# A change to a kernel

A Trainium2 kernel in Tile for eight cores. Each change is traced through the code before it is run; then its result is given, and at the end why.

## The inputs

From the reference program:

~~~python
kernel_name = 'mk_adaln_d1_jaxref_r4_478657'
~~~

The reference program's inputs, by name, type and shape, before any split over the cores:

~~~text
L0_attn_x: bfloat16 [8, 1024, 256]
L0_attn_W_in: bfloat16 [256, 512]
L0_attn_b_in: bfloat16 [512]
L0_attn_conv_w: bfloat16 [256, 1, 4]
L0_attn_conv_b: bfloat16 [256]
L0_attn_W_bc: bfloat16 [256, 32]
L0_attn_b_bc: bfloat16 [32]
L0_attn_W_dt: bfloat16 [256, 256]
L0_attn_b_dt: bfloat16 [256]
L0_attn_A_log: bfloat16 [256, 16]
L0_attn_D: bfloat16 [256]
L0_attn_W_out: bfloat16 [256, 256]
L0_attn_b_out: bfloat16 [256]
L0_attn_ln_g: bfloat16 [256]
L0_attn_ln_b: bfloat16 [256]
L0_ffn_ln_g: bfloat16 [256]
L0_ffn_ln_b: bfloat16 [256]
L0_ffn_aw1: bfloat16 [256, 1024]
L0_ffn_ab1: bfloat16 [1024]
L0_ffn_aw2: bfloat16 [1024, 256]
L0_ffn_ab2: bfloat16 [256]
L0_ffn_gate_w: bfloat16 [256, 6]
L0_ffn_gate_b: bfloat16 [6]
L0_ffn_ew1: bfloat16 [6, 256, 512]
L0_ffn_eb1: bfloat16 [6, 512]
L0_ffn_ew2: bfloat16 [6, 512, 256]
L0_ffn_eb2: bfloat16 [6, 256]
L0_ffn_gens: bfloat16 [4, 256, 256]
L0_ffn_gc_w: bfloat16 [512, 1]
L0_ffn_gc_b: bfloat16 [1]
L0_c: bfloat16 [8, 256]
L0_wmod: bfloat16 [256, 1536]
~~~

## The kernel

This version passes the check below. Parts that the changes do not touch are left out, as marked.

~~~python
import math
import concourse.bass as bass
import concourse.tile as tile
from concourse import masks, mybir
F32 = mybir.dt.float32
FH = mybir.dt.float16
FR = mybir.dt.float32r
BF = mybir.dt.bfloat16
A = mybir.AluOpType
AF = mybir.ActivationFunctionType
PSUM = bass.MemoryType.PSUM
CHUNKS = [256, 384, 256, 128]
LA = 2
GRP = 4
T = 1024
D = 256
E = 6
NS = 16
NG = 4
NQ = NS // NG
EPS = 1e-5
EXPM_SQ = 2
EXPM_Q = 6
def input_shard_spec():
    return {
        "L0_attn_x": (("core_a", "core_b", "hbm"), None, None),
        "L0_c": (("core_a", "core_b", "hbm"), None),
        "L0_ffn_gens": (("core_a", "core_b"), None, None),
    }
def kernel(tc, ins, outs):
    nc = tc.nc
    out = outs[0]
    I = {k[3:]: v for k, v in ins.items()}
    from contextlib import ExitStack
    with ExitStack() as es:
        const = es.enter_context(tc.tile_pool(name="const", bufs=1))
        work = es.enter_context(tc.tile_pool(name="work", bufs=1))
        ps = es.enter_context(tc.tile_pool(name="ps", bufs=1, space=PSUM))
        def ct(shape, dt, name):
            return const.tile(shape, dt, name=name)
        def row_bc(name, n, parts=128, eng=None):
            t = ct([parts, n], BF, "rb_" + name)
            src = I[name]
            ap = src[:] if len(src.shape) == 1 else src[:, :].rearrange("a b -> (a b)")
            (eng or nc.sync).dma_start(out=t[:], in_=ap[None, :].broadcast_to([parts, n]))
            return t
        def col(name, k, parts=128, eng=None):
            t = ct([parts, k], BF, "c_" + name)
            src = I[name]
            ap = src[:] if len(src.shape) == 1 else src[:, :].rearrange("a b -> (a b)")
            (eng or nc.sync).dma_start(out=t[:], in_=ap.rearrange("(k p) -> p k", p=parts))
            return t
        bounds = []
        t0 = 0
# ... lines 55 to 58 left out
        NC = len(CHUNKS)
        S = [dict() for _ in CHUNKS]
        nt0 = CHUNKS[0] // 128
        sched = es.enter_context(tc.manual_schedule())
        xt = ct([128, 8, D], BF, "xt")
        xr = I["attn_x"][0, :, :].rearrange("(j p) d -> p j d", p=128)
        nc.sync.dma_start(out=xt[:, 0:nt0, :], in_=xr[:, 0:nt0, :])
        ccol = ct([128, 2], BF, "ccol")
        nc.sync.dma_start(out=ccol[:], in_=I["c"][0, :].rearrange("(k p) -> p k", p=128))
        w_in = work.tile([128, 2, 2 * D], BF, name="w_in", tag="h2", bufs=1)
        winr = I["attn_W_in"][:, :].rearrange("(k p) m -> p k m", p=128)
        nc.sync.dma_start(out=w_in[:, :, 0:D], in_=winr[:, :, 0:D])
        cwb = work.tile([128, D, 4], BF, name="cwb", tag="he", bufs=3)
        nc.sync.dma_start(
            out=cwb[:].rearrange("p c k -> p (c k)"),
            in_=I["attn_conv_w"][:, :, :].rearrange("c o k -> (c o k)")[None, :].broadcast_to([128, 4 * D]),
        )
        a_log = ct([128, 2, NS], BF, "a_log")
        nc.sync.dma_start(out=a_log[:], in_=I["attn_A_log"][:, :].rearrange("(k p) n -> p k n", p=128))
        wmod = work.tile([128, 2, 6 * D], BF, name="wmod", tag="ha", bufs=2)
        wmr = I["wmod"][:, :].rearrange("(k p) m -> p k m", p=128)
        nc.sync.dma_start(out=wmod[:, :, 0 : 2 * D], in_=wmr[:, :, 0 : 2 * D])
        cw5 = ct([5, D], BF, "cw5")
        cb5 = ct([5, D], BF, "cb5")
        nc.vector.memset(cw5[:], 0.0)
        nc.vector.memset(cb5[:], 0.0)
        with nc.allow_non_contiguous_dma(reason="tiny transposed conv taps"):
            nc.sync.dma_start(out=cw5[0:4, :], in_=I["attn_conv_w"][:, :, :].rearrange("c o k -> (o k) c"))
        nc.sync.dma_start(out=cb5[4:5, :], in_=I["attn_conv_b"][:][None, :])
        bin5 = row_bc("attn_b_in", 2 * D, parts=5)
        w_bc = ct([128, 2, 32], BF, "w_bc")
        nc.sync.dma_start(out=w_bc[:], in_=I["attn_W_bc"][:, :].rearrange("(k p) m -> p k m", p=128))
        b_bc = col("attn_b_bc", 1, parts=32)
        w_dt = ct([128, 2, D], BF, "w_dt")
        nc.sync.dma_start(out=w_dt[:], in_=I["attn_W_dt"][:, :].rearrange("(k p) m -> p k m", p=128))
        b_dt = col("attn_b_dt", 2)
        nc.sync.dma_start(out=xt[:, nt0:8, :], in_=xr[:, nt0:8, :])
        nc.sync.dma_start(out=w_in[:, :, D:], in_=winr[:, :, D:])
        d_col = col("attn_D", 2)
        gens = ct([128, 2, D], BF, "gens")
        epst = ct([128, 1], F32, "epst")
        nc.gpsimd.memset(epst[:], EPS)
        mhalf = ct([128, 1], F32, "mhalf")
        nc.gpsimd.memset(mhalf[:], -0.5)
        mone = ct([128, 1], F32, "mone")
        nc.gpsimd.memset(mone[:], -1.0)
        ebase = ct([128, 1], F32, "ebase")
        nc.gpsimd.memset(ebase[:], math.e)
        wz = work.tile([128, 512], BF, name="wz", tag="mT", bufs=1)
        nc.vector.memset(wz[:], 0.0)
        def warm(n):
            p = ps.tile([128, 512], F32, name="warm", tag="moe0", bufs=1)
            for i in range(n):
                nc.tensor.matmul(p[:], wz[:, 0:128], wz[:], start=True, stop=True)
        idf = ct([128, 128], F32, "idf")
        masks.make_identity(nc, idf[:])
        idb = ct([128, 128], BF, "idb")
        nc.gpsimd.tensor_copy(idb[:], idf[:])
        ones = ct([1, 512], BF, "ones")
        nc.gpsimd.memset(ones[:], 1.0)
        ind5 = ct([5, 516], BF, "ind5")
        nc.gpsimd.memset(ind5[:], 1.0)
        nc.gpsimd.affine_select(
            out=ind5[:], in_=ind5[:], compare_op=A.is_ge, fill=0.0, base=-3, pattern=[[1, 516]], channel_multiplier=1
        )
        n1T = ct([128, 2, 4 + T], BF, "n1T")
        nc.gpsimd.memset(n1T[:, :, 0:4], 0.0)
        hlast = ct([128, 2, NQ, NG], BF, "hlast")
        def mm(shape, dt=F32, name="mm"):
            return ps.tile(shape, dt, name=name, tag="mm", bufs=2)
        def w_(shape, dt, name, bufs=1):
            return work.tile(shape, dt, name=name, tag=name, bufs=bufs)
        def rstd_of(mv, nt, name):
            rs = w_([128, nt], F32, "rs_" + name, 4 if name == "1" else 1)
            nc.gpsimd.tensor_tensor(rs[:], mv[:, :, 1], epst[:].broadcast_to([128, nt]), A.add)
            nc.gpsimd.tensor_tensor(rs[:], rs[:], mhalf[:].broadcast_to([128, nt]), A.pow)
            return rs
        def stats(src, nt, name):
            st = w_([128, nt, 6], F32, "st_" + name)
            mv = w_([128, nt, 2], F32, "mv_" + name, 4 if name == "1" else 1)
            for j in range(nt):
                nc.vector.bn_stats(st[:, j], src[j])
            for j in range(nt):
                nc.vector.bn_aggr(mv[:, j], st[:, j])
            return mv
        sc = ct([128, 2], BF, "sc")
        nc.scalar.activation(sc[:], ccol[:], AF.Silu)
        an = ct([128, 2, NS], F32, "an")
        nc.scalar.activation(an[:], a_log[:], AF.Exp)
        sil = ct([128, 1], BF, "sil")
        nc.scalar.activation(sil[:], sc[:, 0:1], AF.Silu)
        warm(11)
        modc = mm([128, 4], name="modc")
        for i in range(4):
            for k in range(2):
                nc.tensor.matmul(
                    modc[:, i : i + 1], wmod[:, k, i * 128 : (i + 1) * 128], sc[:, k : k + 1],
                    start=(k == 0), stop=(k == 1),
                )
        mc = ct([128, 4], F32, "mc")
        wk = work.tile([128, 4, 2, D], BF, name="wk", tag="wb", bufs=1)
        bias5 = ct([5, D], BF, "bias5")
        F0 = {}
        def front_ln(ci):
            t0, tn = bounds[ci]
            nt = tn // 128
            j0 = t0 // 128
            mv = stats([xt[:, j0 + j, :] for j in range(nt)], nt, "1")
            F0[ci] = (mv, rstd_of(mv, nt, "1"))
        def front_n1(ci):
            t0, tn = bounds[ci]
            nt = tn // 128
            j0 = t0 // 128
            mv, rs = F0[ci]
            n1 = w_([128, nt, D], BF, "n1")
            for j in range(nt):
                nc.vector.tensor_scalar(
                    n1[:, j], xt[:, j0 + j], mv[:, j, 0:1], rs[:, j : j + 1], A.subtract, A.mult
                )
            pt = mm([128, 2, tn], BF, name="ptr")
            for j in range(nt):
                for k in range(2):
                    nc.tensor.transpose(pt[:, k, j * 128 : (j + 1) * 128], n1[:, j, k * 128 : (k + 1) * 128], idb[:])
            F0[ci] = pt
        def front_h(ci):
            t0, tn = bounds[ci]
            pt = F0[ci]
            for k in range(2):
                nc.vector.tensor_scalar(
                    n1T[:, k, 4 + t0 : 4 + t0 + tn], pt[:, k], mc[:, 2 + k : 3 + k], mc[:, k : k + 1], A.mult, A.add
                )
        def front_conv_mm(ci, tags=(None, None)):
            t0, tn = bounds[ci]
            s = S[ci]
            s["pc"] = []
            for cti in range(2):
                if tags[cti] is None:
                    p = mm([128, tn], name="pconv")
                else:
                    p = ps.tile([128, tn], F32, name="pconv", tag=tags[cti], bufs=2 if tags[cti] == "hid" else 1)
                cs = slice(cti * 128, (cti + 1) * 128)
                for k in range(2):
                    for tap in range(4):
                        o = 4 + t0 - 3 + tap
                        nc.tensor.matmul(
                            p[:], wk[:, tap, k, cs], n1T[:, k, o : o + tn], start=(tap == 0 and k == 0), stop=False
                        )
                nc.tensor.matmul(p[:], bias5[:, cs], ind5[:, min(t0, 4) : min(t0, 4) + tn], start=False, stop=True)
                s["pc"].append(p)
        def front_silu(ci):
            t0, tn = bounds[ci]
            s = S[ci]
            xc = ct([128, 2, tn], BF, f"xc{ci}")
            for cti in range(2):
                nc.scalar.activation(xc[:, cti], s["pc"][cti][:], AF.Silu)
            s["xc"] = xc
        def front_bc(ci):
            t0, tn = bounds[ci]
            s = S[ci]
            p = mm([32, tn], name="pbc")
            for k in range(2):
                nc.tensor.matmul(p[:], w_bc[:, k], s["xc"][:, k], start=(k == 0), stop=(k == 1))
            s["pbc"] = p
        def front_bc2(ci):
            t0, tn = bounds[ci]
            s = S[ci]
            p = s["pbc"]
            bc = w_([32, tn], BF, "bc")
            nc.vector.tensor_scalar(bc[:], p[:], b_bc[:, 0:1], None, A.add)
            bcd = nc.dram_tensor(f"bcd{ci}", [32, tn], BF)
            nc.sync.dma_start(out=bcd[:, :], in_=bc[:])
            s["bcd"] = bcd
        def front_gate(ci):
            t0, tn = bounds[ci]
            s = S[ci]
            sg = ct([128, 2, tn], BF, f"sg{ci}")
            for cti in range(2):
                p = mm([128, tn], name="pgate")
                cs = slice(D + cti * 128, D + (cti + 1) * 128)
                nc.tensor.matmul(p[:], bin5[0:1, cs], ones[:, 0:tn], start=True, stop=False)
                for k in range(2):
                    nc.tensor.matmul(p[:], w_in[:, k, cs], n1T[:, k, 4 + t0 : 4 + t0 + tn], start=False, stop=(k == 1))
                nc.scalar.activation(sg[:, cti], p[:], AF.Silu)
            s["sg"] = sg
        def front_dt(ci):
            t0, tn = bounds[ci]
            s = S[ci]
            xc = s["xc"]
            dt_ = ct([128, 2, tn], F32, f"dt{ci}")
            for cti in range(2):
                p = mm([128, tn], name="pdt")
                for k in range(2):
                    nc.tensor.matmul(
                        p[:], w_dt[:, k, cti * 128 : (cti + 1) * 128], xc[:, k], start=(k == 0), stop=(k == 1)
                    )
                nc.scalar.activation(dt_[:, cti], p[:], AF.Softplus, bias=b_dt[:, cti : cti + 1])
            s["dt"] = dt_
        def front_u(ci, ueng):
            t0, tn = bounds[ci]
            s = S[ci]
            u = ct([128, 2, tn], BF, f"u{ci}")
            for cti in range(2):
                ueng.tensor_tensor(u[:, cti], s["dt"][:, cti], s["xc"][:, cti], A.mult)
            s["u"] = u
        U = [(ci, nq, cti) for ci in range(NC) for nq in range(NQ) for cti in range(2)]
        UD = [dict() for _ in U]
        NU = len(U)
        def bcload(gi):
            ci, nq, cti = U[gi]
            t0, tn = bounds[ci]
            b = w_([128, 2, NG, tn], BF, "BC", 3)
            for q in range(2):
                r0 = q * 16 + nq * NG
                nc.sync.dma_start(
                    out=b[:, q].rearrange("p n t -> p (n t)"),
                    in_=S[ci]["bcd"][r0 : r0 + NG, :]
                    .rearrange("n t -> (n t)")[None, :]
                    .broadcast_to([128, NG * tn]),
                )
            UD[gi]["BC"] = UD[gi + 1]["BC"] = b
        def exps(gi):
            ci, nq, cti = U[gi]
            t0, tn = bounds[ci]
            dA = w_([128, NG, tn + 2], FH, "dA", 2 * GRP)
            nc.vector.memset(dA[:, :, 0:2], 0.0)
            for n in range(NG):
                nn = nq * NG + n
                nc.scalar.activation(dA[:, n, 2:], S[ci]["dt"][:, cti], AF.Exp, scale=an[:, cti, nn : nn + 1])
            UD[gi]["dA"] = dA
        def ubmul(gi, eng, half=None):
            ci, nq, cti = U[gi]
            t0, tn = bounds[ci]
            BC = UD[gi]["BC"]
            if half in (None, 0):
                uB = w_([128, NG, tn + 2], BF, "uB", 4)
                UD[gi]["uB"] = uB
                if ci == 0:
                    nc.gpsimd.memset(uB[:, :, 0:2], 0.0)
                else:
                    nc.gpsimd.memset(uB[:, :, 0:1], 0.0)
                    nc.gpsimd.tensor_copy(uB[:, :, 1], hlast[:, cti, nq])
            uB = UD[gi]["uB"]
            ns = slice(0, NG) if half is None else slice(half * NG // 2, (half + 1) * NG // 2)
            nn = NG if half is None else NG // 2
            eng.tensor_tensor(
                uB[:, ns, 2:], BC[:, 0, ns], S[ci]["u"][:, cti][:, None, :].broadcast_to([128, nn, tn]), A.mult
            )
        def scan(gi):
            ci, nq, cti = U[gi]
            t0, tn = bounds[ci]
            h = w_([128, NG, tn + 2], BF, "h", 2)
            d = UD[gi]
            nc.vector.tensor_tensor_scan(
                h[:].rearrange("p n t -> p (n t)"),
                d["dA"][:].rearrange("p n t -> p (n t)"),
                d["uB"][:].rearrange("p n t -> p (n t)"),
# ... lines 315 to 319 left out
        def carry(gi):
            ci, nq, cti = U[gi]
            if ci + 1 < NC:
                nc.gpsimd.tensor_copy(hlast[:, cti, nq], UD[gi]["h"][:, :, CHUNKS[ci] + 1])
        def gmul(gi):
            d = UD[gi]
            nc.vector.tensor_tensor(d["uB"][:, :, 2:], d["h"][:, :, 2:], d["BC"][:, 1], A.mult)
        def ysum(gi):
            ci, nq, cti = U[gi]
            t0, tn = bounds[ci]
            s = S[ci]
            if nq == 0:
                p = ps.tile([128, tn], F32, name="py", tag="py", bufs=2)
                s.setdefault("py", []).append(p)
                nc.tensor.matmul(p[:], diagd[:, cti], s["xc"][:, cti], start=True, stop=False)
            p = s["py"][cti]
            for n in range(NG):
                nc.tensor.matmul(
                    p[:], idb[:], UD[gi]["uB"][:, n, 2:], start=False, stop=(nq == NQ - 1 and n == NG - 1)
                )
            UD[gi].clear()
        W = {}
        def late_loads():
            nc.sync.dma_start(out=gens[:], in_=I["ffn_gens"][0, :, :].rearrange("(k p) m -> p k m", p=128))
            nc.sync.dma_start(out=wmod[:, :, 2 * D :], in_=wmr[:, :, 2 * D :])
            W["w_out"] = ct([128, 2, D], BF, "w_out")
            nc.sync.dma_start(out=W["w_out"][:], in_=I["attn_W_out"][:, :].rearrange("(k p) m -> p k m", p=128))
            W["b_out"] = row_bc("attn_b_out", D, parts=1)
            W["alng"] = row_bc("attn_ln_g", D)
            W["alnb"] = row_bc("attn_ln_b", D)
            W["flng"] = col("ffn_ln_g", 2)
            W["flnb"] = col("ffn_ln_b", 2)
            W["gate_w"] = ct([128, 2, E], BF, "gate_w")
            nc.sync.dma_start(out=W["gate_w"][:], in_=I["ffn_gate_w"][:, :].rearrange("(k p) m -> p k m", p=128))
            W["gate_b"] = row_bc("ffn_gate_b", E, parts=1)
            W["ab1"] = col("ffn_ab1", 8)
            W["eb1"] = ct([128, 24], BF, "eb1")
            nc.sync.dma_start(out=W["eb1"][:], in_=I["ffn_eb1"][:, :].rearrange("e (k p) -> p (e k)", p=128))
            W["ab2"] = row_bc("ffn_ab2", D, parts=1)
            W["gcr"] = row_bc("ffn_gc_w", 2 * D)
            W["gcb"] = row_bc("ffn_gc_b", 1, parts=1)
            W["eb2"] = ct([E, D], BF, "eb2")
            nc.sync.dma_start(out=W["eb2"][:], in_=I["ffn_eb2"][:, :])
            W["aw2"] = ct([128, 8, D], BF, "aw2")
            nc.sync.dma_start(out=W["aw2"][:], in_=I["ffn_aw2"][:, :].rearrange("(k p) m -> p k m", p=128))
        def late_loads2():
            W["aw1"] = ct([128, 2, 4 * D], BF, "aw1")
            nc.sync.dma_start(out=W["aw1"][:], in_=I["ffn_aw1"][:, :].rearrange("(k p) m -> p k m", p=128))
            W["ew1"] = ct([128, E, 2, 512], BF, "ew1")
            W["ew2"] = ct([128, E, 4, D], BF, "ew2")
            for e in range(E):
                nc.sync.dma_start(
                    out=W["ew1"][:, e], in_=I["ffn_ew1"][e, :, :].rearrange("(k p) m -> p k m", p=128)
                )
        def late_loads3():
            for e in range(E):
                nc.sync.dma_start(
                    out=W["ew2"][:, e], in_=I["ffn_ew2"][e, :, :].rearrange("(k p) m -> p k m", p=128)
                )
        P = {}
        modr = ct([128, 6, D], BF, "modr")
        screp = ct([128, 2, 128], BF, "screp")
        def prep_mod(i):
            if i == 1:
                nc.vector.tensor_copy(screp[:], sc[:, :, None].broadcast_to([128, 2, 128]))
            p = mm([128, 512], name="modp")
            for k in range(2):
                nc.tensor.matmul(
                    p[:], screp[:, k], wmod[:, k, i * 512 : (i + 1) * 512], start=(k == 0), stop=(k == 1)
                )
            P[f"modp{i}"] = p
        def prep_mod2(i):
                p = P.pop(f"modp{i}")
                nc.vector.tensor_copy(modr[:, 2 * i : 2 * i + 2, :].rearrange("p a b -> p (a b)"), p[:])
        def clampsign(row, name):
            pos = ct([128, D], BF, name + "_p")
            sgn = w_([128, D], BF, "cl_s")
            nc.vector.tensor_scalar(sgn[:], row, 0.0, 2.0, A.is_ge, A.mult)
            nc.vector.tensor_scalar(sgn[:], sgn[:], -1.0, None, A.add)
            nc.vector.tensor_tensor(pos[:], row, sgn[:], A.mult)
            nc.vector.tensor_scalar(pos[:], pos[:], 0.25, None, A.max)
            nc.vector.tensor_tensor(pos[:], pos[:], sgn[:], A.mult)
            return pos
        def prep_tail():
            ga = clampsign(modr[:, 2], "ga")
            gb = clampsign(modr[:, 5], "gb")
            gag = ct([128, D], BF, "gag")
            gab = ct([128, D], BF, "gab")
            nc.vector.tensor_tensor(gag[:], ga[:], W["alng"][:], A.mult)
            nc.vector.tensor_tensor(gab[:], ga[:], W["alnb"][:], A.mult)
            cb1 = ct([128, D], BF, "cb1")
            nc.vector.tensor_scalar(cb1[:], modr[:, 4], 1.0, None, A.add)
            fl = ct([128, 4], F32, "fl")
            nc.vector.tensor_copy(fl[:, 0:2], W["flng"][:])
            nc.vector.tensor_copy(fl[:, 2:4], W["flnb"][:])
            P.update(gag=gag, gab=gab, cb1=cb1, gb=gb, fl=fl)
        def prep_z(part):
            if part == 0:
                P["vz"] = ct([128, 8], F32, "vz")
                P["junk"] = ct([128, D], BF, "junk")
            vz, junk = P["vz"], P["junk"]
            aw2, gcr = W["aw2"], W["gcr"]
            for m in range(4 * part, 4 * part + 4):
                nc.vector.tensor_tensor_reduce(
                    junk[:], aw2[:, m], gcr[:, 0:D], 1.0, 0.0, A.mult, A.add, vz[:, m : m + 1]
                )
            if part == 0:
                return
            vzb = ct([128, 8], BF, "vzb")
            nc.vector.tensor_copy(vzb[:], vz[:])
            zb = ct([1, 1], F32, "zb")
            nc.vector.tensor_tensor_reduce(junk[0:1, :], W["ab2"][:], gcr[0:1, 0:D], 1.0, 0.0, A.mult, A.add, zb[:])
            zbb = ct([1, 1], BF, "zbb")
            nc.vector.tensor_tensor(zbb[:], zb[:], W["gcb"][:], A.add)
            ab2g = ct([1, D], BF, "ab2g")
            nc.vector.tensor_tensor(ab2g[:], W["ab2"][:], P["gb"][0:1, :], A.mult)
            P.update(vzb=vzb, zbb=zbb, ab2g=ab2g)
        def prep_aw2(half):
            aw2 = W["aw2"]
            hs = slice(half * 2, half * 2 + 2)
            nc.gpsimd.tensor_tensor(aw2[:, hs], aw2[:, hs], P["gb"][:, None, :].broadcast_to([128, 2, D]), A.mult)
        def expm():
            exbuf = work.tile([128, 8, 2, D], FR, name="exbuf", tag="every", bufs=1)
# ... lines 443 to 445 left out
            idr = work.tile([128, 128], FR, name="idr", tag="tmp", bufs=2)
# ... lines 447 to 449 left out
            top = work.tile([128, 128], F32, name="etop", tag="tmp", bufs=2)
# ... lines 451 to 454 left out
            def transp(src, ident):
                p = mm([128, 2, D], name="ptr32")
                for i in range(2):
                    for k in range(2):
                        nc.tensor.matmul(
                            p[:, i, k * 128 : (k + 1) * 128], src[:, k, i * 128 : (i + 1) * 128], ident,
                            start=True, stop=True,
                        )
                return p
            def prod(lT, r, diag=None):
                p = mm([128, 2, D], name="pprod")
                for i in range(2):
                    for k in range(2):
                        nc.tensor.matmul(
                            p[:, i], lT[:, k, i * 128 : (i + 1) * 128], r[:, k], start=(k == 0),
                            stop=(k == 1 and diag is None),
                        )
                    if diag is not None:
                        nc.tensor.matmul(
                            p[:, i, i * 128 : (i + 1) * 128], idr[:], diag, start=False, stop=True
                        )
                return p
            p = transp(gens, idb[:])
            cT = cf[2 * EXPM_Q - 1] * sB
            nc.vector.tensor_scalar(X, gens[:], cT, None, A.mult)
# ... lines 480 to 496 left out
            for sidx in range(EXPM_SQ):
                last = sidx == EXPM_SQ - 1
                if last:
# ... lines 500 to 502 left out
                    )
                else:
                    Yn, YT = Y, cbuf
                p = prod(XT, X)
# ... lines 507 to 511 left out
                X, XT = Yn, YT
            ev = work.tile([128, 8, 4 * D], BF, name="ev", tag="every", bufs=1)
# ... lines 514 to 521 left out
            def E_(i, tr):
                return ev[:, 2 * i, (2 * D if tr else 0) : (4 * D if tr else 2 * D)].rearrange(
                    "p (k d) -> p k d", k=2
                )
            V = E_(3, False)
            for i in (2, 1, 0):
# ... lines 528 to 531 left out
                V = Vn
# ... lines 533 to 539 left out
            rg = ct([128, 2, D], BF, "rg")
            nc.vector.tensor_tensor(rg[:], V[:], P["gb"][:, None, :].broadcast_to([128, 2, D]), A.mult)
            P.update(rzb=rzb, rg=rg)
        def ln_steps(ci):
# ... lines 544 to 546 left out
            s = S[ci]
            bcx = lambda r: r[:, None, :].broadcast_to([128, nt, D])
            xb = xt[:, j0 : j0 + nt]
            def l0():
                y2 = work.tile([128, 2, tn], BF, name="y2", tag="mT", bufs=1)
                for cti in range(2):
                    nc.vector.tensor_tensor(y2[:, cti], s["py"][cti][:], s["sg"][:, cti], A.mult)
                s["y2"] = y2
                nc.gpsimd.tensor_tensor(xb, xb, bcx(P["gab"]), A.add)
            def l1():
                y2 = s["y2"]
                s["pr"] = []
                for jp in range((nt + 1) // 2):
                    js = list(range(jp * 2, min(nt, jp * 2 + 2)))
                    pr = mm([128, 2, D], name="pr")
                    for jj, j in enumerate(js):
                        ts = slice(j * 128, (j + 1) * 128)
# ... lines 564 to 566 left out
                        for k in range(2):
                            nc.tensor.matmul(
                                pr[:, jj, k * 128 : (k + 1) * 128],
                                n1T[:, k, 4 + t0 + j * 128 : 4 + t0 + (j + 1) * 128],
                                idb[:],
                                start=False,
                                stop=(k == 1),
                            )
                        s["pr"].append(pr[:, jj])
            def l2():
                s["mv2"] = stats(s["pr"], nt, "2")
                s["rs2"] = rstd_of(s["mv2"], nt, "2")
            def l3():
                n2 = w_([128, nt, D], BF, "n1")
                for j in range(nt):
                    nc.vector.tensor_scalar(
                        n2[:, j], s["pr"][j], s["mv2"][:, j, 0:1], s["rs2"][:, j : j + 1], A.subtract, A.mult
                    )
                x1 = w_([128, nt, D], BF, "x1", 2)
                nc.vector.tensor_tensor(x1[:], n2[:], bcx(P["gag"]), A.mult)
                nc.vector.tensor_tensor(x1[:], x1[:], xb, A.add)
                s["mv3"] = stats([x1[:, j] for j in range(nt)], nt, "3")
                s["rs3"] = rstd_of(s["mv3"], nt, "3")
                s["x1"] = x1
            def l4():
                x1 = s["x1"]
                h2 = w_([128, nt, D], BF, "h2")
                for j in range(nt):
                    nc.vector.tensor_scalar(
                        h2[:, j], x1[:, j], s["mv3"][:, j, 0:1], s["rs3"][:, j : j + 1], A.subtract, A.mult
                    )
                nc.vector.tensor_tensor(h2[:], h2[:], bcx(P["cb1"]), A.mult)
                nc.vector.tensor_tensor(h2[:], h2[:], bcx(modr[:, 3]), A.add)
                s["mv4"] = stats([h2[:, j] for j in range(nt)], nt, "4")
                s["rs4"] = rstd_of(s["mv4"], nt, "4")
                s["h2"] = h2
            def l5():
                h2, x1 = s["h2"], s["x1"]
                n4 = w_([128, nt, D], BF, "n1")
                for j in range(nt):
                    nc.vector.tensor_scalar(
                        n4[:, j], h2[:, j], s["mv4"][:, j, 0:1], s["rs4"][:, j : j + 1], A.subtract, A.mult
                    )
                pt = mm([128, 2, tn], BF, name="ptr4")
                for j in range(nt):
                    for k in range(2):
                        nc.tensor.transpose(
                            pt[:, k, j * 128 : (j + 1) * 128], n4[:, j, k * 128 : (k + 1) * 128], idb[:]
                        )
                s["pt"] = pt
            def l6():
                h2, x1 = s["h2"], s["x1"]
                n4T = w_([128, 2, tn], BF, "n4T", 2)
                fl = P["fl"]
                for k in range(2):
                    nc.vector.tensor_scalar(
                        n4T[:, k], s["pt"][:, k], fl[:, k : k + 1], fl[:, 2 + k : 3 + k], A.mult, A.add
                    )
                s.update(n4T=n4T, base=x1)
            def l7():
                h2, x1 = s["h2"], s["x1"]
                nc.gpsimd.tensor_tensor(h2[:], h2[:], bcx(P["gb"]), A.mult)
                nc.gpsimd.tensor_tensor(x1[:], h2[:], x1[:], A.add)
            return [l0, l1, l2, l3, l4, l5, l6, l7]
        def ffn_fns(ci):
            t0, tn = bounds[ci]
            nt = tn // 128
            s = S[ci]
            def logits():
                n4T = s["n4T"]
                pl = mm([128, nt, 8], name="pl")
                for j in range(nt):
                    nc.tensor.matmul(pl[:, j, 0:E], ones[:, 0:128], W["gate_b"][:], start=True, stop=False)
# ... lines 640 to 647 left out
            def route1():
# ... lines 649 to 654 left out
                ex_, e1, p1, th = (df[:, :, i] for i in range(4))
                bc1 = lambda c: c[:].broadcast_to([128, nt])
                g = nc.gpsimd
                g.tensor_tensor(e1, mx[:, :, 1], mx[:, :, 0], A.subtract)
# ... lines 659 to 664 left out
                w2 = w_([128, nt, E], F32, "w2")
                b3 = lambda a: a[:, :, None].broadcast_to([128, nt, E])
                nc.vector.tensor_tensor(w1[:], lg[:, :, 0:E], b3(mx[:, :, 0]), A.is_ge)
                nc.vector.tensor_tensor(w2[:], lg[:, :, 0:E], b3(mx[:, :, 1]), A.is_ge)
                s.update(df=df, w1=w1, w2=w2)
            def route2():
                w1, w2 = s["w1"], s["w2"]
                b3 = lambda a: a[:, :, None].broadcast_to([128, nt, E])
                nc.vector.tensor_tensor(w1[:], w1[:], b3(s["df"][:, :, 3]), A.mult)
                nc.vector.tensor_tensor(w2[:], w2[:], b3(s["df"][:, :, 0]), A.mult)
                wtk = w_([128, nt, E], BF, "wtk")
                nc.vector.tensor_tensor(wtk[:], w1[:], w2[:], A.add)
                pw = mm([E, tn], BF, name="pw")
                for j in range(nt):
                    nc.tensor.transpose(pw[:, j * 128 : (j + 1) * 128], wtk[:, j], idb[:])
                s["pw"] = pw
            def route3():
                wT = w_([E, tn], BF, "wT", 2)
                nc.vector.tensor_copy(wT[:], s["pw"][:])
                wd = nc.dram_tensor(f"wd{ci}", [E, tn], BF)
                nc.sync.dma_start(out=wd[:, :], in_=wT[:])
                wb = w_([128, E, tn], BF, "wb")
                nc.sync.dma_start(
                    out=wb[:].rearrange("p n t -> p (n t)"),
                    in_=wd[:, :].rearrange("n t -> (n t)")[None, :].broadcast_to([128, E * tn]),
                )
                s.update(wT=wT, wb=wb)
            def abel(lo, hi):
                for m in range(lo, hi):
                    if m == 0:
                        s["ha"] = work.tile([128, 8, tn], BF, name="ha", tag="ha", bufs=2)
                    p = ps.tile([128, tn], F32, name="phid", tag="hid", bufs=2)
                    for k in range(2):
                        nc.tensor.matmul(
                            p[:], W["aw1"][:, k, m * 128 : (m + 1) * 128], s["n4T"][:, k], start=(k == 0),
                            stop=(k == 1),
                        )
                    nc.scalar.activation(s["ha"][:, m], p[:], AF.Gelu, bias=W["ab1"][:, m : m + 1])
            def hid(e):
                he = work.tile([128, 4, tn], BF, name="he", tag="he", bufs=3)
                s.setdefault("he", {})[e] = he
                for m in range(4):
                    p = ps.tile([128, tn], F32, name="phid", tag="hid", bufs=2)
                    for k in range(2):
                        nc.tensor.matmul(
                            p[:], W["ew1"][:, e, k, m * 128 : (m + 1) * 128], s["n4T"][:, k], start=(k == 0),
                            stop=(k == 1),
                        )
                    nc.scalar.activation(he[:, m], p[:], AF.Gelu, bias=W["eb1"][:, e * 4 + m : e * 4 + m + 1])
            def wmul(e, eng=None):
                he = s["he"][e]
                (eng or nc.vector).tensor_tensor(
                    he[:], he[:], s["wb"][:, e][:, None, :].broadcast_to([128, 4, tn]), A.mult
                )
            def second(e):
                he = s["he"][e]
                if e == 0:
                    s["pm"] = [ps.tile([128, tn], F32, name=f"pm{i}", tag=f"moe{i}", bufs=1) for i in range(2)]
# ... lines 723 to 727 left out
                    for i in range(2):
                        nc.tensor.matmul(
                            s["pm"][i][:], W["ew2"][:, e, m, i * 128 : (i + 1) * 128], he[:, m], start=False,
                            stop=(e == E - 1 and m == 3),
                        )
            def fin_m():
                mT = w_([128, 2, tn], BF, "mT")
                for i in range(2):
                    nc.scalar.copy(mT[:, i], s["pm"][i][:])
                s["mT"] = mT
                s["ot"] = w_([128, nt, D], BF, "ot", 2)
                s["tz"] = w_([128, nt, 3], F32, "tz", 2)
                s["pa"] = {}
            def fin_a(j):
                mT = s["mT"]
                ha = s["ha"]
                ts = slice(j * 128, (j + 1) * 128)
                pz = mm([128, 1], name="pz")
                nc.tensor.matmul(pz[:], ones[:, 0:128], P["zbb"][:], start=True, stop=False)
                pa = ps.tile([128, 2, D], F32, name="pa", tag="hid", bufs=2)
                nc.tensor.matmul(pa[:, 0], ones[:, 0:128], P["ab2g"][:], start=True, stop=False)
                for m in range(8):
                    nc.tensor.matmul(pa[:, 0], ha[:, m, ts], W["aw2"][:, m], start=False, stop=(m == 7))
                    nc.tensor.matmul(pz[:], ha[:, m, ts], P["vzb"][:, m : m + 1], start=False, stop=False)
                for k in range(2):
                    nc.tensor.matmul(pa[:, 1], mT[:, k, ts], P["rg"][:, k], start=(k == 0), stop=(k == 1))
                    nc.tensor.matmul(pz[:], mT[:, k, ts], P["rzb"][:, k : k + 1], start=False, stop=(k == 1))
                tz = s["tz"]
                nc.scalar.activation(tz[:, j, 0:1], pz[:], AF.Tanh, scale=0.5)
                s["pa"][j] = pa
            def fin_b(j):
                tz = s["tz"]
                pa = s["pa"][j]
                nc.vector.tensor_scalar(tz[:, j, 1:2], tz[:, j, 0:1], 0.5, 0.5, A.mult, A.add)
                nc.vector.tensor_scalar(tz[:, j, 2:3], tz[:, j, 0:1], -0.5, 0.5, A.mult, A.add)
                tmp = w_([128, D], BF, "tmp", 2)
                nc.vector.scalar_tensor_tensor(tmp[:], pa[:, 0], tz[:, j, 2:3], s["base"][:, j], A.mult, A.add)
                nc.vector.scalar_tensor_tensor(s["ot"][:, j], pa[:, 1], tz[:, j, 1:2], tmp[:], A.mult, A.add)
            def send():
                every = w_([128, 8, nt * D], BF, "every")
                mine = s["ot"][:].rearrange("p a b -> p (a b)")
                with tc.collective(replica_groups=[list(range(8))], shared_outs=[every[:]], sems=1) as cc:
                    (recv,) = cc.sems
                    inc = cc.remote_dma_broadcast_einops(every[:], mine, remote_sem=recv, repeat="R p f -> S p R f")
                    cc.wait_inc(recv, inc, acquire=[every[:]])
                for r in range(8):
                    nc.sync.dma_start(
                        out=out[r, t0 : t0 + tn, :].rearrange("(j p) d -> p j d", p=128),
                        in_=every[:, r].rearrange("p (j d) -> p j d", j=nt),
                    )
            class Fns:
                pass
            f = Fns()
            f.logits, f.route1, f.route2, f.route3 = logits, route1, route2, route3
            f.abel, f.hid, f.wmul, f.second = abel, hid, wmul, second
            f.fin_m, f.fin_a, f.fin_b, f.send, f.nt = fin_m, fin_a, fin_b, send, nt
            return f
        diagd = ct([128, 2, 128], BF, "diagd")
        def wkmul(k, eng):
            eng.tensor_tensor(
                wk[:, :, k],
                w_in[:, k, 0:D][:, None, :].broadcast_to([128, 4, D]),
                cwb[:].rearrange("p c k -> p k c"),
                A.mult,
            )
        front_ln(0)
        front_n1(0)
        wkmul(0, nc.vector)
        wkmul(1, nc.gpsimd)
        nc.vector.tensor_copy(mc[:, 0:2], modc[:, 0:2])
        nc.vector.tensor_scalar(mc[:, 2:4], modc[:, 2:4], 1.0, None, A.add)
        warm(2)
        front_h(0)
        nc.vector.tensor_tensor(bias5[:], bin5[:, 0:D], cw5[:], A.mult)
        nc.vector.tensor_tensor(bias5[:], bias5[:], cb5[:], A.add)
        front_conv_mm(0)
        front_silu(0)
        nc.vector.tensor_scalar(an[:], an[:], -1.0, None, A.mult)
        for c in range(1, NC):
            front_ln(c)
        front_bc(0)
        front_bc2(0)
        bcload(0)
        bcload(2)
        front_dt(0)
        late_loads()
        front_n1(1)
        front_u(0, nc.vector)
        front_h(1)
        front_n1(2)
        front_h(2)
        front_conv_mm(1, ("hid", "hid"))
        for gi in range(2 * GRP):
            exps(gi)
        ubmul(0, nc.vector)
        ubmul(1, nc.gpsimd)
        BG = {}
        def at(slot, pos, *fns):
            BG.setdefault((slot, pos), []).extend(fns)
        at(0, 1, lambda: front_conv_mm(2, ("moe0", "moe1")), late_loads2)
        at(0, 1, lambda: front_n1(3))
        at(0, 2, lambda: front_h(3))
        for k in range(2):
            at(0, 2, lambda k=k: nc.gpsimd.tensor_tensor(
                diagd[:, k], idb[:], d_col[:, k : k + 1].broadcast_to([128, 128]), A.mult))
        at(1, 0, lambda: prep_mod(1))
        at(1, 2, lambda: prep_mod2(1))
        at(1, 2, lambda: prep_mod(2))
        at(2, 1, lambda: prep_mod2(2))
        at(2, 2, prep_tail)
        at(2, 0, lambda: front_conv_mm(3), lambda: [front_silu(c) for c in range(1, NC)], late_loads3)
        at(3, 0, lambda: front_bc(1))
        at(3, 1, lambda: front_bc2(1), lambda: [front_gate(c) for c in range(2)])
        at(4, 0, lambda: [front_gate(c) for c in range(2, NC)])
        at(4, 1, lambda: [front_dt(c) for c in range(1, NC)])
        at(5, 0, lambda: [front_bc(c) for c in range(2, NC)])
        at(5, 1, lambda: [front_bc2(c) for c in range(2, NC)])
        at(5, 2, lambda: front_u(1, nc.gpsimd))
        at(6, 1, lambda: prep_z(0))
        at(7, 1, lambda: prep_z(1))
        at(7, 2, lambda: front_u(2, nc.gpsimd), lambda: front_u(3, nc.gpsimd))
        for i in range(4):
            at(9 + i, 2, lambda i=i: prep_aw2(i))
        ex = expm()
        for i in range(25):
            at(3 + i // 2, 2 * (i % 2), lambda: next(ex, None))
        FN = [ffn_fns(ci) for ci in range(NC)]
        LS = [ln_steps(ci) for ci in range(NC)]
        def lane(ci):
            b = 8 * (ci + 1)
            f = FN[ci]
            L = LS[ci]
            q = lambda fn, *a: (lambda: fn(*a))
            at(b, 1, L[0], L[1])
            at(b + 1, 0, L[2])
            at(b + 1, 1, L[3])
            at(b + 2, 0, L[4])
            at(b + 2, 1, L[5])
            at(b + 3, 0, L[6], f.logits)
            at(b + 3, 1, f.route1, q(f.abel, 0, 4))
            at(b + 3, 2, q(f.abel, 4, 8), L[7])
            at(b + 4, 0, f.route2)
            at(b + 4, 1, f.route3)
            if ci + 2 < NC:
                at(b + 6, 1, q(f.hid, 0))
                at(b + 6, 2, q(f.hid, 1))
                at(b + 7, 0, q(f.wmul, 0), q(f.second, 0), q(f.hid, 2))
                at(b + 7, 1, q(f.wmul, 1), q(f.second, 1), q(f.hid, 3))
                at(b + 8, 0, q(f.wmul, 2), q(f.second, 2))
                at(b + 9, 0, q(f.wmul, 3), q(f.second, 3))
                at(b + 10, 1, q(f.hid, 4))
                at(b + 10, 2, q(f.hid, 5))
                at(b + 11, 1, q(f.wmul, 4), q(f.second, 4))
                at(b + 12, 0, q(f.wmul, 5), q(f.second, 5), f.fin_m)
                pos = [(b + 12 + i // 3, i % 3) for i in range(1, 9)]
                for j in range(f.nt):
                    at(*pos[j], q(f.fin_a, j))
                    at(*pos[j + 1], q(f.fin_b, j))
                at(b + 15, 2, f.send)
            else:
                at(b + 4, 2, q(f.hid, 0))
                at(b + 5, 1, q(f.hid, 1))
                at(b + 6, 1, q(f.hid, 2))
                at(b + 7, 0, q(f.wmul, 0), q(f.second, 0))
        for ci in range(NC - 1):
            lane(ci)
        expsched = {6: range(8, 12)}
        for gi in range(8, NU, 4):
            expsched[gi] = range(gi + 4, min(gi + 8, NU))
        def run(gi, pos):
            for f in BG.pop((gi, pos), []):
                f()
        for gi in range(NU):
            for k in expsched.get(gi, ()):
                exps(k)
            if gi > 0:
                carry(gi - 1)
                ysum(gi - 1)
            if gi + LA < NU:
                ubmul(gi + LA, nc.gpsimd, 0)
            run(gi, 0)
            if gi + LA < NU:
                ubmul(gi + LA, nc.gpsimd, 1)
            scan(gi)
            run(gi, 1)
            if gi + 4 < NU and gi % 2 == 0:
                bcload(gi + 4)
            gmul(gi)
            run(gi, 2)
        for key in sorted(BG):
            run(*key)
        f, L, p = FN[NC - 1], LS[NC - 1], FN[NC - 2]
        ysum(NU - 1)
        L[0]()
        L[1]()
        p.wmul(1)
        p.second(1)
        p.hid(3)
        L[2]()
        p.wmul(2)
        p.second(2)
        p.hid(4)
        L[3]()
        p.wmul(3)
        p.second(3)
        p.hid(5)
        L[4]()
        p.wmul(4)
        p.second(4)
        L[5]()
        p.wmul(5)
        p.second(5)
        p.fin_m()
        L[6]()
        f.logits()
        f.abel(0, 4)
        f.route1()
        p.fin_a(0)
        f.route2()
        f.abel(4, 8)
        p.fin_b(0)
        f.route3()
        L[7]()
        for j in range(1, p.nt):
            p.fin_a(j)
            p.fin_b(j)
        p.send()
        for e in range(E):
            f.hid(e)
            f.wmul(e)
            if e:
                f.second(e - 1)
# ... lines 960 to 966 left out
~~~

## The check

Each version is built for the chip and then run in the instruction-level simulator with its race detector on. The run must end, and the outputs must be finite and agree with the reference within bounds. A version can fail by a data race, a semaphore race, a deadlock, NaN or inf, wrong values, a read of memory that it has not written, or a refusal by the build. The simulator fills memory that was never written with NaN and refuses most reads of bytes that still belong to an earlier tile. Tile gives a tile its slot at its first write; tiles of one tag take their slots in the order in which the code first writes them, while other ready work may be reordered; a deadlock over slots is found when the kernel is built.

## Change 1, to the kernel above

~~~diff
--- before.py
+++ after.py
@@ -124,8 +124,8 @@
         n1T = ct([128, 2, 4 + T], BF, "n1T")
         nc.gpsimd.memset(n1T[:, :, 0:4], 0.0)
         hlast = ct([128, 2, NQ, NG], BF, "hlast")
-        def mm(shape, dt=F32, name="mm"):
-            return ps.tile(shape, dt, name=name, tag="mm", bufs=2)
+        def mm(shape, dt=F32, name="mm", tag="mm"):
+            return ps.tile(shape, dt, name=name, tag=tag, bufs=1 if tag.startswith("moe") else 2)
         def w_(shape, dt, name, bufs=1):
             return work.tile(shape, dt, name=name, tag=name, bufs=bufs)
         def rstd_of(mv, nt, name):
@@ -165,7 +165,7 @@
             j0 = t0 // 128
             mv = stats([xt[:, j0 + j, :] for j in range(nt)], nt, "1")
             F0[ci] = (mv, rstd_of(mv, nt, "1"))
-        def front_n1(ci):
+        def front_n1(ci, tag="mm"):
             t0, tn = bounds[ci]
             nt = tn // 128
             j0 = t0 // 128
@@ -175,7 +175,7 @@
                 nc.vector.tensor_scalar(
                     n1[:, j], xt[:, j0 + j], mv[:, j, 0:1], rs[:, j : j + 1], A.subtract, A.mult
                 )
-            pt = mm([128, 2, tn], BF, name="ptr")
+            pt = mm([128, 2, tn], BF, name="ptr", tag=tag)
             for j in range(nt):
                 for k in range(2):
                     nc.tensor.transpose(pt[:, k, j * 128 : (j + 1) * 128], n1[:, j, k * 128 : (k + 1) * 128], idb[:])
@@ -187,15 +187,12 @@
                 nc.vector.tensor_scalar(
                     n1T[:, k, 4 + t0 : 4 + t0 + tn], pt[:, k], mc[:, 2 + k : 3 + k], mc[:, k : k + 1], A.mult, A.add
                 )
-        def front_conv_mm(ci, tags=(None, None)):
+        def front_conv_mm(ci, tags=("mm", "mm")):
             t0, tn = bounds[ci]
             s = S[ci]
             s["pc"] = []
             for cti in range(2):
-                if tags[cti] is None:
-                    p = mm([128, tn], name="pconv")
-                else:
-                    p = ps.tile([128, tn], F32, name="pconv", tag=tags[cti], bufs=2 if tags[cti] == "hid" else 1)
+                p = mm([128, tn], name="pconv", tag=tags[cti])
                 cs = slice(cti * 128, (cti + 1) * 128)
                 for k in range(2):
                     for tap in range(4):
@@ -228,25 +225,25 @@
             bcd = nc.dram_tensor(f"bcd{ci}", [32, tn], BF)
             nc.sync.dma_start(out=bcd[:, :], in_=bc[:])
             s["bcd"] = bcd
-        def front_gate(ci):
+        def front_gate(ci, tags=("mm", "mm")):
             t0, tn = bounds[ci]
             s = S[ci]
             sg = ct([128, 2, tn], BF, f"sg{ci}")
             for cti in range(2):
-                p = mm([128, tn], name="pgate")
+                p = mm([128, tn], name="pgate", tag=tags[cti])
                 cs = slice(D + cti * 128, D + (cti + 1) * 128)
                 nc.tensor.matmul(p[:], bin5[0:1, cs], ones[:, 0:tn], start=True, stop=False)
                 for k in range(2):
                     nc.tensor.matmul(p[:], w_in[:, k, cs], n1T[:, k, 4 + t0 : 4 + t0 + tn], start=False, stop=(k == 1))
                 nc.scalar.activation(sg[:, cti], p[:], AF.Silu)
             s["sg"] = sg
-        def front_dt(ci):
+        def front_dt(ci, tags=("mm", "mm")):
             t0, tn = bounds[ci]
             s = S[ci]
             xc = s["xc"]
             dt_ = ct([128, 2, tn], F32, f"dt{ci}")
             for cti in range(2):
-                p = mm([128, tn], name="pdt")
+                p = mm([128, tn], name="pdt", tag=tags[cti])
                 for k in range(2):
                     nc.tensor.matmul(
                         p[:], w_dt[:, k, cti * 128 : (cti + 1) * 128], xc[:, k], start=(k == 0), stop=(k == 1)
@@ -790,6 +787,7 @@
                 cwb[:].rearrange("p c k -> p k c"),
                 A.mult,
             )
+        TG = [("mm", "mm"), ("hid", "hid"), ("moe0", "moe1"), ("py", "py"), ("mm", "mm"), ("hid", "hid")]
         front_ln(0)
         front_n1(0)
         wkmul(0, nc.vector)
@@ -800,52 +798,53 @@
         front_h(0)
         nc.vector.tensor_tensor(bias5[:], bin5[:, 0:D], cw5[:], A.mult)
         nc.vector.tensor_tensor(bias5[:], bias5[:], cb5[:], A.add)
-        front_conv_mm(0)
+        front_conv_mm(0, TG[0])
         front_silu(0)
-        nc.vector.tensor_scalar(an[:], an[:], -1.0, None, A.mult)
         for c in range(1, NC):
             front_ln(c)
-        front_bc(0)
-        front_bc2(0)
-        bcload(0)
-        bcload(2)
-        front_dt(0)
-        late_loads()
-        front_n1(1)
-        front_u(0, nc.vector)
-        front_h(1)
-        front_n1(2)
-        front_h(2)
-        front_conv_mm(1, ("hid", "hid"))
+        for c in range(1, NC):
+            front_n1(c, TG[c][0])
+            front_h(c)
+            if c == 1:
+                front_bc(0)
+            front_conv_mm(c, TG[c])
+            front_silu(c)
+            if c == 1:
+                front_bc2(0)
+                bcload(0)
+                bcload(2)
+                late_loads()
+        for c in range(NC):
+            front_gate(c, TG[c])
+        nc.vector.tensor_scalar(an[:], an[:], -1.0, None, A.mult)
+        for c in range(NC):
+            front_dt(c, TG[c])
+            if c == 0:
+                front_u(0, nc.vector)
+                ubmul(0, nc.vector)
+                ubmul(1, nc.gpsimd)
         for gi in range(2 * GRP):
             exps(gi)
-        ubmul(0, nc.vector)
-        ubmul(1, nc.gpsimd)
+        for c in range(1, NC):
+            front_bc(c)
+            front_bc2(c)
+        for k in range(2):
+            nc.gpsimd.tensor_tensor(diagd[:, k], idb[:], d_col[:, k : k + 1].broadcast_to([128, 128]), A.mult)
+        prep_mod(1)
+        prep_mod(2)
+        prep_mod2(1)
+        prep_mod2(2)
+        late_loads2()
+        prep_tail()
         BG = {}
         def at(slot, pos, *fns):
             BG.setdefault((slot, pos), []).extend(fns)
-        at(0, 1, lambda: front_conv_mm(2, ("moe0", "moe1")), late_loads2)
-        at(0, 1, lambda: front_n1(3))
-        at(0, 2, lambda: front_h(3))
-        for k in range(2):
-            at(0, 2, lambda k=k: nc.gpsimd.tensor_tensor(
-                diagd[:, k], idb[:], d_col[:, k : k + 1].broadcast_to([128, 128]), A.mult))
-        at(1, 0, lambda: prep_mod(1))
-        at(1, 2, lambda: prep_mod2(1))
-        at(1, 2, lambda: prep_mod(2))
-        at(2, 1, lambda: prep_mod2(2))
-        at(2, 2, prep_tail)
-        at(2, 0, lambda: front_conv_mm(3), lambda: [front_silu(c) for c in range(1, NC)], late_loads3)
-        at(3, 0, lambda: front_bc(1))
-        at(3, 1, lambda: front_bc2(1), lambda: [front_gate(c) for c in range(2)])
-        at(4, 0, lambda: [front_gate(c) for c in range(2, NC)])
-        at(4, 1, lambda: [front_dt(c) for c in range(1, NC)])
-        at(5, 0, lambda: [front_bc(c) for c in range(2, NC)])
-        at(5, 1, lambda: [front_bc2(c) for c in range(2, NC)])
-        at(5, 2, lambda: front_u(1, nc.gpsimd))
+        at(1, 2, lambda: front_u(1, nc.gpsimd))
+        at(2, 2, late_loads3)
+        at(3, 2, lambda: front_u(2, nc.gpsimd))
+        at(5, 2, lambda: front_u(3, nc.gpsimd))
         at(6, 1, lambda: prep_z(0))
         at(7, 1, lambda: prep_z(1))
-        at(7, 2, lambda: front_u(2, nc.gpsimd), lambda: front_u(3, nc.gpsimd))
         for i in range(4):
             at(9 + i, 2, lambda i=i: prep_aw2(i))
         ex = expm()
@@ -891,7 +890,7 @@
                 at(b + 7, 0, q(f.wmul, 0), q(f.second, 0))
         for ci in range(NC - 1):
             lane(ci)
-        expsched = {6: range(8, 12)}
+        expsched = {4: range(8, 12)}
         for gi in range(8, NU, 4):
             expsched[gi] = range(gi + 4, min(gi + 8, NU))
         def run(gi, pos):
~~~

### Trace

1. The diff, hunk by hunk.
 - `mm` gains `tag`, with `bufs=1` for `moe*` and 2 otherwise.
 - `front_n1` gains `tag` for its PSUM tile `ptr`.
 - `front_conv_mm` always goes through `mm`, with default tags `("mm","mm")`.
 - `front_gate` and `front_dt` gain `tags`.
 - `TG` lists tag pairs: c=0 mm, c=1 hid, c=2 moe0/moe1, c=3 py.
 - The prologue now runs n1, h, conv, silu, gate, dt and bc for all four chunks, then `diagd`, `prep_mod`, `late_loads2` and `prep_tail`. The negation of `an` moves after the gates.
 - The matching `at(...)` entries go. `front_u(1..3)` move to slots 1, 3 and 5, and `late_loads3` to (2,2).
 - `expsched` issues `exps(8..11)` at gi=4 instead of 6.

2. PSUM space. The tags are mm 2, hid 2, moe0 1, moe1 1, py 2, which is 8 banks before and after. Does a new user disagree on `bufs`? `ysum` asks py with 2, `abel` asks hid with 2, `second` and `warm` ask moe with 1. `mm(...)` yields the same counts. The largest new tile is `ptr` for c=1, `[128, 2, 384]` BF = 1536 bytes, and a pconv of 384 F32 is also 1536 bytes. Each fits a 2 KiB bank.

3. The hid trip, c=1. `front_n1(1,"hid")` takes hid slot 0. `front_h(1)` reads it. `front_bc(0)` writes pbc in mm. `front_conv_mm(1)` takes hid slot 1, then slot 0, which is free once `front_h(1)` has read. That read stands earlier in the code and does not depend on the conv. `front_silu(1)` reads both pconv tiles at once.

4. The moe trip, c=2. `ptr` takes moe0, whose earlier tenant is `warm(2)`, written only by PE and with no later reader. `front_h(2)` reads `ptr`, and only after that does pconv need moe0. Can one buffer make PE wait on something behind itself? `front_h(2)` needs `mc` and the transposes, all earlier. pconv cti=1 takes moe1. No cycle.

5. The py trip, c=3. `ptr` takes py slot 0, pconv takes slots 1 and 0, gate takes 1 and 0, dt takes 1 and 0. Each is read by `front_h`, `front_silu` or its own activation before the next need. `ysum(0)` at gi=1 then allocates py after `front_dt(3)`, whose Softplus reads lie earlier in the code. The two running py accumulators keep two slots with no front user left in the loop.

6. The mm tag. Slots go modc, ptr0, pconv0 twice, pbc0. pbc0 is read in `front_bc2(0)`, after conv(1), and between them nothing allocates in mm. Gate(0) and dt(0) follow, then pbc1..3, each read by its `front_bc2`. `prep_mod(1)` and `prep_mod(2)` are both live before either `prep_mod2`, so two slots hold modp1 and modp2. The next mm user is `expm` at slot 3, after both copies. Would a third allocation fall between? `prep_mod` only allocates one each, so no.

7. Stale accumulate bits in banks now shared between transposes and matmuls. The conv begins with `start=(tap == 0 and k == 0)`, gate and dt begin with start True, and `ysum` begins `diagd` with `start=True`. The Trainium skill's PSUM page says such a first matmul clears the bits over the bank and quadrants written and overwrites, so earlier tenants cannot leak in. No two groups are open in one bank, because each tile has its own bank and closes before the slot passes on.

8. Conv halo. The conv for c reads `n1T[:, k, o : o + tn]` with o from `4+t0-3`, so three columns come from chunk c-1. `front_h(c-1)` precedes `front_h(c)`, which precedes conv(c). For c=1, t0=256, columns 257..259 were written by `front_h(0)`, whose range ends at 260. Columns 0..3 are zeroed by the memset. Closed.

9. SBUF single-buffer tiles. `n1` has one slot; its readers are the transposes in the same `front_n1`, so the next chunk's write waits on PE work already issued. `bc` has one slot; `front_bc2(c)` stores it to `bcd{c}` by DMA, and the next write waits on that DMA. On the sync queue those stores come after `late_loads`, whose loads write fresh const tiles and `wmod[:, :, 2*D:]`, with nothing pending on them. The queue drains.

10. `mv_1` and `rs_1` have 4 buffers, and four chunks are live at most. The entries `F0[ci]` are tuples until `front_n1(ci)` replaces them with `pt`; `front_h(c)` comes directly after. Good for c=1..3.

11. The sign of `an`. Exp writes it on ACT, the DVE multiply by -1 is now after the gates, and the first reader is `exps(0)`, after the dt loop. All `exps` use negated values.

12. Chunk 0 in the dt loop. `front_u(0)` needs `S[0]["dt"]`, just set, and `xc`. `ubmul(0)` needs `UD[0]["BC"]`, set by `bcload(0)` in the c==1 branch, which also sets `UD[1]`. The `bcload(0)` source is `bcd0`, written by `front_bc2(0)` right before it. uB uses two of its 4 slots.

13. `exps(8..11)` at gi=4. dA has 8 slots. exps 8..11 reuse the slots of units 0..3, whose `scan(0..3)` ran at gi=0..3. `S[1]["dt"]` exists from the prologue. At gi=8, exps 12..15 need slots 4..7, scanned by gi=7. The earlier trigger keeps one full group of margin.

14. `u` deadlines. `ubmul(8)` runs at gi=6; `front_u(1)` is at (1,2). `ubmul(16)` runs at gi=14 against (3,2), and `ubmul(24)` at gi=22 against (5,2). `bcload(8)` runs at gi=4, after `bcd1` in the prologue. The BC ring of 3 keeps its unchanged sequence 0, 2, 4, and so on.

15. `diagd`. The pool ops on `idb` and `d_col` write SBUF only, legal on GpSimd, and stand before `ysum(0)`. The tile's `ct` call precedes `wkmul`.

16. `prep_tail` reads `modr[:, 2..5]` and `W["alng"]`, `W["flng"]` and others. `prep_mod2(1)` writes rows 2-3, `prep_mod2(2)` writes 4-5, and `late_loads()` has filled W. Is `wmod` beyond 512 loaded before `prep_mod(1)`? Yes, in `late_loads`. `late_loads2` creates `W["ew2"]` before `late_loads3` at (2,2); the first `hid`/`second` are much later.

17. Reused weights. `w_in` shares h2; its last reader is now gate(3) in the prologue, and `l4` writes h2 at slot 10. `wk` shares wb; conv(3) precedes `route3` at slot 12. `wmod` (ha) and `cwb` (he) end earlier than before. The bodies of `expm` and the start line in `l1` are left out; neither is changed, and the removals only take mm users out of their slots.

18. Forecast. No slot need stands before the release it waits for, every moved read follows its writer, and no space is added. The riskiest new access is the single-buffer moe0 use by `ptr` then pconv for c=2, closed by `front_h(c)` standing before `front_conv_mm(c, TG[c])`. The change is expected to pass.

Verdict before the run: it passes the check (chance of passing: 90 in 100).

### Result

The version passed the check.

## Why change 1 passed

A near version deadlocked:

~~~text
concourse.bass_interp.DeadlockException: Deadlock detected!
Tile modp_567 (needed by I-568, InstMatmult from kernel.py::384) is waiting for a slot of tag 'mm' of pool 'ps' (bufs=2); all of that tag's slots are held by pbc_510, pbc_513.
Tile dA_707 (needed by I-709, InstActivation from kernel.py::283) is waiting for a slot of tag 'dA' (without tag= or offset=, a tile's tag is its name) of pool 'work' (bufs=8); all of that tag's slots are held by dA_516, dA_522, dA_528, dA_534, dA_540, dA_546, dA_552, dA_558.
If the tiles on a line above must be live at the same time, raise bufs= for their tag or give some of them another tag.
[cut]
~~~

From that version to this one:

~~~diff
--- before.py
+++ after.py
@@ -824,16 +824,14 @@
                 ubmul(0, nc.vector)
                 ubmul(1, nc.gpsimd)
+        for gi in range(2 * GRP):
+            exps(gi)
         for c in range(1, NC):
             front_bc(c)
-        for gi in range(2 * GRP):
-            exps(gi)
+            front_bc2(c)
         for k in range(2):
             nc.gpsimd.tensor_tensor(diagd[:, k], idb[:], d_col[:, k : k + 1].broadcast_to([128, 128]), A.mult)
         prep_mod(1)
-        front_bc2(1)
+        prep_mod(2)
         prep_mod2(1)
-        prep_mod(2)
-        for c in range(2, NC):
-            front_bc2(c)
         prep_mod2(2)
         late_loads2()
~~~

The likeliest break was the two-slot `mm` tag at the end of the prologue, where three `pbc` tiles and two `modp` tiles follow one another. Here each `front_bc(c)` is followed directly by `front_bc2(c)`, whose `nc.vector.tensor_scalar` reads `pbc` and ends its use. So every `pbc` is read before `prep_mod(1)` and `prep_mod(2)` take the two slots, and both `prep_mod2` calls read them before another `mm` tile is wanted.

The near version called `front_bc` for chunks 1 to 3 first, then `prep_mod(1)`, `front_bc2(1)` and `prep_mod2(1)`, and only later `front_bc2(2)` and `front_bc2(3)`. The message has `modp_567` waiting with `mm` held by `pbc_510` and `pbc_513`. These are likely the tiles of chunks 2 and 3: `pbc_513` comes just before `dA_516`. Freeing either needs `front_bc2(2)` or `front_bc2(3)`, behind `prep_mod2(1)` on the Vector engine, and that reads the `modp` not yet written. This is a cycle.

The `dA_707` line likely follows from it, since the scans that free `dA` never come. The deciding rule, that a tile waits until a slot of its tag is released, comes from the message.

On a chip. No chip run of this version is shown, and a pass in the simulator leaves that open.

The trace in hindsight. Step 6 decided it: it counts "pbc1..3, each read by its `front_bc2`" and then two live `modp` tiles in two slots, the very tag on which the near version stopped.

Step 9 is false for chunk 0. It says "those stores come after `late_loads`", but `front_bc2(0)` issues the `bcd0` store before `bcload(0)`, `bcload(2)` and `late_loads()`; only the stores of chunks 1 to 3 come after. The finding stands.

Step 17 is false on `cwb`: its printed readers are `wkmul(0)` and `wkmul(1)`, which the diff does not move, so only `wmod` ends earlier. Step 16 lists one row too many: `prep_tail` reads rows 2, 4 and 5 of `modr`, and row 3 is read later in `l4`. Neither slip changes the finding.

The pass settles the doubts about slot order in `hid`, `moe0` and `py`, and about the `dA` ring with `exps(8..11)` at gi=4. Step 17 names `expm` and `l1` as left out. Step 13 uses scans whose body is partly unprinted.

To carry over. When a change pulls several producers of one PSUM tag forward, count the tiles alive at each new first write and check that the read freeing a slot is not queued, on its engine, behind a read of the tile that waits.
